# A change to a kernel

A Trainium2 kernel in raw Bass. Each change is traced through the code before it is run; then its result is given, and at the end why.

## The inputs

The reference program's inputs, by name, type and shape:

~~~text
L0_attn_x: float32 [1, 1024, 256]
L0_attn_Wq: float32 [256, 256]
L0_attn_bq: float32 [256]
L0_attn_Wk: float32 [256, 256]
L0_attn_bk: float32 [256]
L0_attn_Wv: float32 [256, 256]
L0_attn_bv: float32 [256]
L0_attn_Wo: float32 [256, 256]
L0_attn_bo: float32 [256]
L0_ffn_gate_w: float32 [16, 256]
L0_ffn_gate_b: float32 [16]
L0_ffn_w1: float32 [16, 176, 256]
L0_ffn_b1: float32 [16, 176]
L0_ffn_w2: float32 [16, 256, 176]
L0_ffn_b2: float32 [16, 256]
L0_ffn_w3: float32 [16, 176, 256]
L0_ffn_b3: float32 [16, 176]
L0_ffn_ws1: float32 [352, 256]
L0_ffn_bs1: float32 [352]
L0_ffn_ws2: float32 [256, 352]
L0_ffn_bs2: float32 [256]
L0_ffn_ws3: float32 [352, 256]
L0_ffn_bs3: float32 [352]
L1_attn_W_qkv: float32 [256, 3072]
L1_attn_W_out: float32 [2048, 256]
L1_attn_s: float32 [1, 8, 4]
L1_ffn_ln1_w: float32 [256]
L1_ffn_ln2_w: float32 [256]
L1_ffn_Wq: float32 [256, 256]
L1_ffn_Wk: float32 [256, 256]
L1_ffn_Wv: float32 [256, 256]
L1_ffn_Wo: float32 [256, 256]
L1_ffn_A: float32 [256, 16]
L1_ffn_B: float32 [16, 1024]
L1_ffn_W_in_base: float32 [1024, 256]
L1_ffn_W_up_base: float32 [1024, 256]
L1_ffn_W_down: float32 [256, 1024]
L2_attn_Wq: float32 [2048, 256]
L2_attn_Wk: float32 [2048, 256]
L2_attn_Wv: float32 [2048, 256]
L2_attn_Wg: float32 [2048, 256]
L2_attn_Wo: float32 [256, 2048]
L2_attn_Ws1: float32 [16, 256]
L2_attn_Ws2: float32 [1024, 16]
L2_attn_bs2: float32 [1024]
L2_attn_g_norm_weight: float32 [128]
L2_ffn_gate: float32 [256, 32]
L2_ffn_gate_up_proj: float32 [32, 256, 192]
L2_ffn_down_proj: float32 [32, 96, 256]
L3_attn_Wq: float32 [256, 256]
L3_attn_Wv: float32 [256, 256]
L3_attn_Wg: float32 [256, 256]
L3_attn_Wo: float32 [256, 256]
L3_attn_beta: float32 [16]
L3_attn_ln_g: float32 [256]
L3_attn_ln_b: float32 [256]
L3_ffn_gate_weight: float32 [16, 256]
L3_ffn_expert_bias: float32 [16]
L3_ffn_gate_proj: float32 [16, 128, 256]
L3_ffn_up_proj: float32 [16, 128, 256]
L3_ffn_down_proj: float32 [16, 256, 128]
L3_ffn_shared_gate: float32 [128, 256]
L3_ffn_shared_up: float32 [128, 256]
L3_ffn_shared_down: float32 [256, 128]
~~~

## The kernel

This version passes the check below. Parts that the changes do not touch are left out, as marked.

~~~python
import numpy as np
import concourse.bass as bass
from concourse import mybir
from contextlib import ExitStack
F32 = mybir.dt.float32
F32R = mybir.dt.float32r
BF16 = mybir.dt.bfloat16
ALU = mybir.AluOpType
ACT = mybir.ActivationFunctionType
AX = mybir.AxisListType
P = 128
T = 1024
D = 256
DC = D // P
HALF = 512
NH = T // HALF
# ... lines 17 to 23 left out
class Core:
    def __init__(self, nc, ctx):
        self.nc = nc
        self.pair = [ctx.enter_context(nc.psum_tensor(f"bank{i}", [P, 2, HALF], F32)) for i in range(4)]
        self.bank = [self.pair[i // 2][:, i % 2, :] for i in range(8)]
        sb = lambda name, shape, dt=F32: ctx.enter_context(nc.sbuf_tensor(name, shape, dt))
# ... lines 30 to 37 left out
        self.ident_b = sb("ident_b", [P, P], BF16)
        self.eps5 = sb("eps5", [P, 1])
        self.eps6 = sb("eps6", [P, 1])
    def pool_copy(self, pool, dst, src):
        one = self.ones_r[:, 0:1].bitcast(F32)
        for _ in range(len(src.shape) - 2):
            one = one.unsqueeze(1)
# ... lines 45 to 55 stand in the diff
            act.dma_start(core.ident[:, :], consts[:, C_IDENT:C_IDENT + P]).then_inc(c_loaded, 16)
            act.wait_ge(c_loaded, 32)
        @block.gpsimd
        def _(pool):
            pool.memset(core.eps5[:, :], 1e-5).then_inc(made, 1)
            pool.memset(core.eps6[:, :], 1e-6).then_inc(made, 1)
            pool.wait_ge(c_loaded, 32)
            pool.tensor_scalar(core.zero_r[:, :], core.ident[:, :], 0.0, None, ALU.mult).then_inc(made, 1)
            pool.tensor_scalar(core.ones_r[:, :], core.ident[:, :], 0.0, 1.0, ALU.mult, ALU.add).then_inc(made, 1)
            pool.tensor_copy(core.ident_b[:, :], core.ident[:, :]).then_inc(made, 1)
# ... lines 66 to 72 stand in the diff
            sp.wait_ge(stored, 16)
def norm(nc, core, name, src, center, eps, dst=None, gain=None, split=True, shift=None, sync=None, gpsimd=None,
         tensor=None, room=None):
    dst = core.xn if dst is None else dst
    with ExitStack() as ctx:
        sem = lambda n: nc.alloc_semaphore(f"{name}_{n}")
        sb = lambda n, shape, dt=F32: ctx.enter_context(nc.sbuf_tensor(f"{name}_{n}", shape, dt))
        mean_ready, xc_ready, sq_ready, var_ready, std_ready = map(sem, ("mean", "xc", "sq", "var", "std"))
        rstd_ready, spread, xn_ready, hi_ready, lo_ready, scaled = map(
            sem, ("rstd", "spread", "xn", "hi", "lo", "scaled"))
        root_loaded = sem("root_loaded")
        sq = sb("sq", [P, DC, T]) if room is None else room[:, 0:DC, :]
        std = sb("std", [P, TB])
# ... lines 86 to 97 stand in the diff
                for c in range(DC):
                    mm = pe.matmul(core.bank[2 + t // HB][:, t % HB:t % HB + 1], sq[:, c, t * P:(t + 1) * P],
                                   core.mean_w[:, 0:1], start=c == 0, stop=c == DC - 1)
                return mm
            def spread_inverse(h):
                pe.wait_ge(rstd_ready, h + 1)
                for b in range(HB):
# ... lines 105 to 128 left out
        def _(dve):
# ... lines 130 to 149 left out
            if shift is not None:
                dve.wait_ge(xn_ready, DC)
                for c in range(DC):
                    dve.tensor_scalar(dst[:, c, half(0)], dst[:, c, half(0)], gain[:, c:c + 1],
                                      shift[:, c:c + 1], ALU.mult, ALU.add).then_inc(scaled, 1)
            scale(1)
            if shift is not None:
                dve.wait_ge(xn_ready, 2 * DC)
                for c in range(DC):
                    dve.tensor_scalar(dst[:, c, half(1)], dst[:, c, half(1)], gain[:, c:c + 1],
                                      shift[:, c:c + 1], ALU.mult, ALU.add).then_inc(scaled, 1)
            if split and gain is None:
                for h in range(NH):
                    dve.wait_ge(hi_ready, DC * (h + 1))
                    dve.tensor_tensor(core.xl[:, 1, half(h)], dst[:, 1, half(h)],
                                      core.xh[:, 1, half(h)].bitcast(F32), ALU.subtract).then_inc(lo_ready, 1)
            if split and gain is not None:
                for n in range(DC * NH):
                    h, c = n // DC, n % DC
                    dve.wait_ge(hi_ready, n + 1)
                    dve.scalar_tensor_tensor(core.xl[:, c, half(h)], dst[:, c, half(h)], gain[:, c:c + 1],
                                             core.xh[:, c, half(h)].bitcast(F32), ALU.mult,
                                             ALU.subtract).then_inc(lo_ready, 1)
        @block.gpsimd
        def _(pool):
            if gpsimd is not None:
                gpsimd(pool)
            if split and gain is None:
                for h in range(NH):
                    pool.wait_ge(hi_ready, DC * h + 1)
                    pool.tensor_tensor(core.xl[:, 0, half(h)], dst[:, 0, half(h)],
                                       core.xh[:, 0, half(h)].bitcast(F32), ALU.subtract).then_inc(lo_ready, 1)
        @block.scalar
        def _(act):
            act.activation(root[:, :], eps[:, :], ACT.Sqrt).then_inc(root_loaded, 1)
            for n in range(DC * NH):
                h, c = n // DC, n % DC
                if center:
                    act.wait_ge(xc_ready, n + 1)
                act.activation(sq[:, c, half(h)], xc[:, c, half(h)], ACT.Square).then_inc(sq_ready, 1)
            for h in range(NH):
                act.wait_ge(var_ready, h + 1)
                act.activation(std[:, h * HB:(h + 1) * HB], core.bank[2 + h][:, 0:HB], ACT.Sqrt,
                               bias=eps[:, :]).then_inc(std_ready, 1)
            if split:
                for h in range(NH):
                    for c in range(DC):
                        act.wait_ge(xn_ready, DC * h + c + 1)
                        act.activation(core.xh[:, c, half(h)], dst[:, c, half(h)], ACT.Copy,
# ... lines 199 to 205 stand in the diff
                for c in range(DC):
                    act.activation(core.xh[:, c, half(h)], core.xn[:, c, half(h)], ACT.Copy,
                                   scale=gain[:, c:c + 1]).then_inc(hi_ready, 1)
        @block.vector
        def _(dve):
            for h in range(NH):
                for c in range(DC):
                    dve.wait_ge(hi_ready, DC * h + c + 1)
                    dve.scalar_tensor_tensor(core.xl[:, c, half(h)], core.xn[:, c, half(h)], gain[:, c:c + 1],
                                             core.xh[:, c, half(h)].bitcast(F32), ALU.mult,
                                             ALU.subtract).then_inc(lo_ready, 1)
# ... lines 217 to 228 left out
def moe(nc, core, name, w_dram, n_chunks, n_ahead, kind=None, E=16, top_k=0, gate_w=None, bias_row=None, sel_w=None,
# ... lines 230 to 234 left out
    with ExitStack() as ctx:
        sem = lambda n: nc.alloc_semaphore(f"{name}_{n}")
        sb = lambda n, shape, dt=F32: ctx.enter_context(nc.sbuf_tensor(f"{name}_{n}", shape, dt))
# ... lines 238 to 254 left out
        if routed:
            gate_in, bias_in, sel_in, b2_in = map(sem, ("gate_in", "bias_in", "sel_in", "b2_in"))
            logits_ready, shifted, exp_ready, cw_ready, chain, made, sel_ready = map(
                sem, ("lg", "sh", "ex", "cw", "chain", "made", "sel_ready"))
# ... lines 259 to 307 left out
        def first_split(pool):
            if routed:
                pool.memset(parts[:, :, :], 0.0).then_inc(made, 1)
                pool.wait_ge(made, 1)
                pool.memset(parts[:, :, 96:97], 1.0).then_inc(made, 1)
# ... lines 313 to 316 left out
                if t % (TB // NH) == 0:
                    pe.wait_ge(normed, DC * (t // (TB // NH) + 1))
                for c in range(DC):
                    mm = pe.matmul(logits[:, t, :], core.xn[:, c, t * P:(t + 1) * P], gw[:, c, :],
                                   start=c == 0, stop=c == DC - 1)
            mm.then_inc(logits_ready, 1)
        if routed:
# ... lines 324 to 330 stand in the diff
            with eng.Fori(0, (n_chunks - n_ahead) // 2) as i:
                for j in range(2):
                    body(i * 2 + (n_ahead + j), i + (n_ahead + j) // 2, (n_ahead + j) % 2)
        def plain(c):
            return not routed or (isinstance(c, int) and c < first)
        @block.sync
        def _(sp):
            def load_next(c, i, slot):
                if isinstance(c, int) and c < 2:
                    return
                sp.wait_ge(raw_free, c - 1)
                load(sp, c, slot)
            chunks(sp, load_next)
        @block.gpsimd
        def _(pool):
            def split(c, i, slot):
                if not isinstance(c, int) or c >= 2:
                    pool.wait_ge(y_done, c * 2 - 2)
                if not isinstance(c, int) or c:
                    split_weights(pool, c, i, slot)
                if routed and isinstance(c, int) and c == 1:
                    pool.wait_ge(sel_in, 16)
                    pool.tensor_copy(sel[:, :], sel_raw[:, :]).then_inc(sel_ready, 1)
                    if b2_dram is not None:
                        pool.wait_ge(b2_in, 16)
                        core.pool_copy(pool, b2h[:, :], b2[:, :]).then_inc(b2_split, 1)
                        pool.wait_ge(b2_split, 1)
                        pool.tensor_tensor(b2l[:, :], b2[:, :], b2h[:, :].bitcast(F32),
                                           ALU.subtract).then_inc(b2_split, 1)
            chunks(pool, split)
# ... lines 361 to 474 left out
        def _(dve):
# ... lines 476 to 522 left out
            def weigh():
# ... lines 524 to 532 left out
                dve.wait_ge(made, 2)
# ... lines 534 to 604 left out
def decay_attention(nc, core, w_dram, cols_dram, before):
    with ExitStack() as outer:
        sbo = lambda n, shape, dt=F32: outer.enter_context(nc.sbuf_tensor(f"l3a_{n}", shape, dt))
# ... lines 608 to 614 left out
        with ExitStack() as ctx:
            sem = lambda n: nc.alloc_semaphore(f"l3a_{n}")
            raw = ctx.enter_context(nc.sbuf_tensor("l3a_raw", [P, DC, 4 * D], F32))
            states = ctx.enter_context(nc.sbuf_tensor("l3a_states", [P, DC, T], F32))
            w_in = [sem(f"w_in{j}") for j in range(4)]
            hi, lo, cols_in, lam_ready, v_ready, q_ready, g_ready = map(
                sem, ("hi", "lo", "cols", "lam", "v", "q", "g"))
# ... lines 622 to 629 left out
            def low(pool, j):
                part = srcs[j][0]
                pool.wait_ge(hi, j + 1)
                pool.tensor_tensor(wl[:, :, part], raw[:, :, part], wh[:, :, part].bitcast(F32),
                                   ALU.subtract).then_inc(lo, 1)
            def first_splits(pool):
                for j in range(AHEAD):
                    part = srcs[j][0]
                    pool.wait_ge(w_in[j], 16)
# ... lines 639 to 645 stand in the diff
                    part = srcs[j][0]
                    act.wait_ge(w_in[j], 16)
                    act.activation(wh[:, :, part], raw[:, :, part], ACT.Copy).then_inc(hi, 1)
                act.wait_ge(cols_in, 16)
                act.activation(lam[:, :], cols[:, 0, :], ACT.Sigmoid).then_inc(lam_ready, 1)
                for n in range(DC * NH):
                    m, h = n // NH, n % NH
                    act.wait_ge(g_ready, n + 1)
                    act.activation(gate[:, m, half(h)], core.bank[4 + n][:, :], ACT.Silu).then_inc(gate_ready, 1)
            @block.gpsimd
# ... lines 656 to 661 stand in the diff
                    for n in range(DC * NH):
                        m, h = n // NH, n % NH
                        w = slice(part + m * P, part + (m + 1) * P)
                        gemm3(pe, core.bank[banks(n)][:, :], [wh[:, k, w] for k in range(DC)],
                              [wl[:, k, w] for k in range(DC)], [core.xh[:, k, half(h)] for k in range(DC)],
                              [core.xl[:, k, half(h)] for k in range(DC)]).then_inc(ready, 1)
                pe.wait_ge(lo, 1)
                project(V, lambda n: n, v_ready)
                pe.wait_ge(lo, 2)
                project(Q, lambda n: 4 + n, q_ready)
                pe.wait_ge(lo, 3)
                pe.wait_ge(y_ready, DC * NH)
                project(G, lambda n: 4 + n, g_ready)
            @block.vector
            def _(dve):
                dve.wait_ge(lam_ready, 1)
                for n in range(DC * NH):
                    m, h = n // NH, n % NH
                    dve.wait_ge(v_ready, n + 1)
                    if h:
                        dve.wait_ge(state_ready, n)
                    dve.tensor_tensor_scan(states[:, m, half(h)], lam[:, m:m + 1].to_broadcast([P, HALF]),
                                           core.bank[n][:, :],
                                           states[:, m, HALF - 1:HALF] if h else 0.0,
                                           ALU.mult, ALU.add).then_inc(state_ready, 1)
                for n in range(DC * NH):
                    m, h = n // NH, n % NH
                    dve.wait_ge(q_ready, n + 1)
                    dve.wait_ge(state_ready, n + 1)
                    dve.tensor_tensor(y[:, m, half(h)], core.bank[4 + n][:, :], states[:, m, half(h)],
                                      ALU.mult).then_inc(y_ready, 1)
        norm(nc, core, "l3a_ln", y, True, core.eps5, dst=y, gain=cols[:, 1, :], shift=cols[:, 2, :], split=False)
# ... lines 694 to 700 stand in the diff
                    for c in range(DC):
                        dve.tensor_tensor(y[:, c, half(h)], y[:, c, half(h)], gate[:, c, half(h)],
                                          ALU.mult).then_inc(yg, 1)
                    for c in range(DC):
                        dve.wait_ge(yh, DC * h + c + 1)
                        dve.tensor_tensor(core.xl[:, c, half(h)], y[:, c, half(h)], core.xh[:, c, half(h)].bitcast(F32),
                                          ALU.subtract).then_inc(yl, 1)
                add_banks(dve, core, out_ready, added)
            @block.scalar
            def _(act):
                for h in range(NH):
                    for c in range(DC):
                        act.wait_ge(yg, DC * h + c + 1)
                        act.activation(core.xh[:, c, half(h)], y[:, c, half(h)], ACT.Copy).then_inc(yh, 1)
            @block.tensor
            def _(pe):
                for h in range(NH):
                    pe.wait_ge(yl, DC * (h + 1))
                    for m in range(DC):
                        w = slice(O + m * P, O + (m + 1) * P)
                        gemm3(pe, core.bank[DC * h + m][:, :], [wh[:, k, w] for k in range(DC)],
                              [wl[:, k, w] for k in range(DC)], [core.xh[:, k, half(h)] for k in range(DC)],
                              [core.xl[:, k, half(h)] for k in range(DC)]).then_inc(out_ready, 1)
# ... lines 724 to 729 left out
def project(nc, core, name, n_chunks, w_dram, tables, out, biases, v_w, v_bias, v_out, v_heads, v_dim,
# ... lines 731 to 734 left out
    with ExitStack() as ctx:
        sem = lambda n: nc.alloc_semaphore(f"{name}_{n}")
        sb = lambda n, shape, dt=F32: ctx.enter_context(nc.sbuf_tensor(f"{name}_{n}", shape, dt))
# ... lines 738 to 771 left out
        def first_splits(pool):
            for c in range(AHEAD):
                pool.wait_ge(w_in[c], 16)
                core.pool_copy(pool, wh[:, c, :], raw[:, c, 0:WC]).then_inc(w_hi, 1)
                pool.wait_ge(w_hi, c + 1)
                pool.tensor_tensor(wl[:, c, :], raw[:, c, 0:WC], wh[:, c, :].bitcast(F32),
                                   ALU.subtract).then_inc(w_split, 1)
            pool.wait_ge(w_split, AHEAD)
            pool.sem_inc(raw_free, AHEAD)
# ... lines 781 to 787 stand in the diff
            with eng.Fori(0, ROUNDS) as i:
                for slot in range(SLOTS):
                    body(i * SLOTS + slot, i, slot)
        def with_splits_ahead(eng, split, body):
            if ROUNDS > 1:
                with eng.Fori(0, ROUNDS - 1) as i:
                    for slot in range(SLOTS):
                        ahead = slot + 2
                        split(i * SLOTS + ahead, i + ahead // SLOTS, ahead % SLOTS)
                        body(i * SLOTS + slot, i, slot)
            for c in range(n_chunks - SLOTS, n_chunks):
                if c + 2 < n_chunks:
                    split(c + 2, ROUNDS - 1, (c + 2) % SLOTS)
# ... lines 801 to 813 left out
        def _(sp):
            if ROUNDS > 1:
                with sp.Fori(0, ROUNDS - 1) as i:
                    for slot in range(SLOTS):
                        c = i * SLOTS + (SLOTS + slot)
                        sp.wait_ge(raw_free, i * SLOTS + (slot + 1))
                        sp.dma_start(raw[:, slot, :], w_dram[c]).then_inc(w_in[slot], 16)
            if sync is not None:
                sync(sp, written)
        @block.gpsimd
        def _(pool):
            pool.sem_inc(sin_done, 2)
            def times_sin(c, i, slot):
                for h in range(NH):
                    k = c * 2 + h
                    pool.wait_ge(out_done, k + 7)
                    pool.wait_ge(swapped, k * 2 + 2)
                    pool.tensor_tensor(t2[:, h, :], swap[:, h, :], tab[:, 1, half(h)],
                                       ALU.mult).then_inc(sin_done, 1)
            if rope:
                pool.wait_ge(tab_in, 16)
                with_splits_ahead(pool, lambda c, i, slot: split_low(pool, c, i, slot), times_sin)
            if gpsimd is not None:
                gpsimd(pool, written)
# ... lines 838 to 860 left out
        def _(act):
            def evacuate(c, i, slot):
                act.wait_ge(w_split, c + 1)
                for h in range(NH):
# ... lines 865 to 867 left out
                    if rope:
                        act.wait_ge(sin_done, k + 1)
                        for lo in (0, 64):
                            dst, src = swap[lo:lo + 64, h, :], bank[64 - lo:P - lo, :]
                            if biases is None:
                                act.activation(dst, src, ACT.Copy).then_inc(swapped, 1)
                            else:
                                act.activation(dst, src, ACT.Identity, bias=column(bcol, lo, lo + 64, c, 1)
# ... lines 876 to 941 left out
def attend_causal(nc, core, name, qk, v, scale, masks_dram, before, sync, gpsimd):
# ... lines 943 to 955 left out
    after = [[] for _ in range(len(steps) + 6)]
# ... lines 957 to 976 left out
    after = [[e for k in ("A", "MP", "DR") for e in es if e[0] in k] for es in after]
# ... lines 978 to 988 left out
    with ExitStack() as ctx:
        sem = lambda n: nc.alloc_semaphore(f"{name}_{n}")
        sb = lambda n, shape, dt=F32: ctx.enter_context(nc.sbuf_tensor(f"{name}_{n}", shape, dt))
        c_in, made, hi, lo = sem("c_in"), sem("made"), sem("hi"), (sem("lo0"), sem("lo1"))
        lo_again, rounded = sem("lo_again"), sem("rounded")
# ... lines 994 to 1019 left out
        def first_low(dve, written):
            low(dve, 0, lo[0])
        def constants(pool):
            pool.memset(put[:, :, :, :].bitcast(F32), 0.0).then_inc(made, 1)
            pool.wait_ge(made, 1)
            columns = core.ident[:, :].rearrange("p (n v u) -> p v u n", v=4, u=2)
            for kind, places in enumerate(PLACES):
                rows = put[:, kind, :, :].rearrange("p v (u n) -> p v u n", u=2)
                for s in places:
                    pool.tensor_scalar(rows[:, :, :, 16 * s:16 * s + 16], columns, 1.0, None,
                                       ALU.mult).then_inc(made, 1)
            pool.tensor_tensor(one_row[:, :], core.ident[:, 48:49], core.ident[:, 112:113], ALU.add).then_inc(made, 1)
        def masks(pool, written):
            low(pool, 1, lo_again)
            pool.memset(mpos[:, :, :, :].bitcast(F32), 0.0).then_inc(made, 1)
            pool.wait_ge(c_in, 16)
            pool.tensor_copy(mk[:, :, :], mk_raw[:, :, :]).then_inc(made, 1)
            pool.tensor_scalar(nident[:, :], core.ident[:, :], -1.0, None, ALU.mult).then_inc(made, 1)
        before(constants, sync=masks_in, gpsimd=masks, scalar=first_high, vector=first_low)
        qt = sb("qt", [P, 2 * SLOTS, T], F32R)
        kt = sb("kt", [P, 2 * SLOTS, T], F32R)
        mseg = sb("mseg", [P, 2, 4, 4, 2])
        prob = sb("prob", [P, NP, HALF])
        ou = sb("ou", [P, 2, HALF])
# ... lines 1044 to 1050 stand in the diff
            return ring[use[key] % 2]
        def wait_spare(pe, key):
            if key in FIRST:
                if FIRST.index(key) >= 2:
                    pe.wait_ge(rounded, FIRST.index(key) - 1)
                return
            u = use[key] - 2
# ... lines 1058 to 1075 left out
        def _(sp):
            sync(sp)
        @block.gpsimd
        def _(pool):
            for c in range(2, 4):
                low(pool, c, lo[1])
            gpsimd(pool)
        @block.tensor
        def _(pe):
            def mask(pe, out, kind, c, u):
                rows = slice(64 * u, 64 * u + 64)
                return pe.matmul(out, mk[rows, kind, c * P:(c + 1) * P], mk[rows, kind, 2 * P:2 * P + 64], start=False,
                                 stop=c == 1, tile_position=(64 * u, 0))
            def place(i, c):
# ... lines 1090 to 1095 stand in the diff
                    pe.matmul(ps[:, t, :], put[:, 2 * c, i % 4, :], HI[g][:, c, half(t)], start=True, stop=False)
                    mm = pe.matmul(ps[:, t, :], put[:, 2 * c + 1, i % 4, :], LO[g][:, c, half(t)], start=False,
                                   stop=True)
                mm.then_inc(first_placed if ("P", i, c) in FIRST else a_ready, 1)
            def maxima(x):
                w = visits[x][0]
                Q, h = UNITS[w]
# ... lines 1103 to 1307 left out
def attend_window(nc, core, name, qk, k_dram, v, scale, groups, spread_dram, masks_dram, sink, before, sync, gpsimd):
# ... lines 1309 to 1323 left out
    BAND = P + 64
# ... lines 1325 to 1351 left out
    with ExitStack() as ctx:
        sem = lambda n: nc.alloc_semaphore(f"{name}_{n}")
        sb = lambda n, shape, dt=F32: ctx.enter_context(nc.sbuf_tensor(f"{name}_{n}", shape, dt))
        c_in, kn_in, prep, keys_out = sem("c_in"), sem("kn_in"), sem("prep"), sem("keys_out")
# ... lines 1356 to 1393 left out
        def constants(pool, written):
            pool.wait_ge(c_in, 64)
            pool.tensor_scalar(mk[:, :, :], mk_raw[:, :, :], 1.0, None, ALU.mult).then_inc(prep, 1)
            pool.tensor_scalar(mk_rows[:, :], mk_rows_raw, 1.0, None, ALU.mult).then_inc(prep, 1)
            pool.memset(mpos[:, :, :].bitcast(F32), 0.0).then_inc(prep, 1)
            pool.tensor_scalar(sk8[:, :], sk[:, :], 1.0 / scale, None, ALU.mult).then_inc(prep, 1)
            pool.tensor_scalar(nident[:, :], core.ident[:, :], -1.0, None, ALU.mult).then_inc(prep, 1)
# ... lines 1401 to 1407 left out
        before(sync=first_in, gpsimd=constants, vector=first_keys)
# ... lines 1409 to 1414 left out
        ql = sb("ql", [P, 2, PER, T], F32R)
        k1 = sb("k1", [P, PER, T], F32R)
        QA = (core.xh, core.xl)
        st_k = qk[:, NQ + 3, :]
        slot_of = [stage[:, x, :] for x in range(2)] + [prob[:, x, :] for x in range(10)] + [qk[:, NQ + 2, half(x)] for x in range(2)]
        sum_of = [qk[:, NQ, :], qk[:, NQ + 1, :], core.xn[:, 0, :]]
        sum_of = [m.rearrange("p (a q) -> p a q", a=PER) for m in sum_of]
# ... lines 1422 to 1428 stand in the diff
            return n * len(SEGS) + (k if n else FIRST.index(k)) + 1
        def rows_of(n, kind="M"):
            return PER * (n + (n > 0 or kind == "N"))
        def steps_of(n, kind="M"):
            return 2 * (n + (n > 0 or kind == "N"))
        def wait_spare(pe, key):
            u = use[key] - 2
# ... lines 1436 to 1453 left out
        def _(sp):
# ... lines 1455 to 1466 left out
            for n in range(BATCHES):
                G = n // 4 + 1
                if n % 4 in (1, 2) and G < groups:
                    keys(G, n % 4 - 1)
                if n + 2 < BATCHES:
                    queries(n + 2)
            sp.wait_ge(kn_steps, 4 * groups)
# ... lines 1474 to 1479 stand in the diff
            for a in range(PER):
                queries_low(pool, 0, a)
            for n in range(BATCHES):
                for i, (h, kb) in enumerate(TILES):
                    if not kb:
                        continue
                    for a in range(PER):
# ... lines 1487 to 1499 left out
        def _(pe):
            def maxima(n, k):
# ... lines 1502 to 1511 left out
                lo, hi = masked(k)
                for a in range(PER):
                    mm = pe.matmul(ps[:, a, :], QA[n % 2][HI[a], a, qb * P:(qb + 1) * P],
                                   kn[HI[a], G % 2, a, half(s)], start=True, stop=lo >= hi, tile_position=(64 * a, 0))
                if lo >= hi:
# ... lines 1517 to 1520 left out
            def mask_maxima(n, k):
                qb, s = SEGS[k]
                lo, hi = masked(k)
                if lo >= hi:
                    return
                ps = spare(("A", n, k))
                for c in range((lo - (qb + 1) * P + BAND) // 64, 3):
# ... lines 1528 to 1543 left out
            def scores(n, i, a):
# ... lines 1545 to 1562 left out
                lo, hi = max(kb * P, h * HALF), min(kb * P + BAND, (h + 1) * HALF)
                pe.matmul(bank[:, :], kn[:, G % 2, a, keys], QA[n % 2][:, a, half(h)], start=True, stop=False)
                mm = pe.matmul(bank[:, :], k1[:, a, keys], ql[:, n % 2, a, half(h)], start=False, stop=lo >= hi)
                if lo < hi:
                    mm = pe.matmul(bank[:, lo - h * HALF:hi - h * HALF], core.ident_b[:, :],
                                   mk[:, 0, lo - kb * P:hi - kb * P], start=False, stop=True)
# ... lines 1569 to 1600 left out
                ps = spare(("R", n))
                for b in range(TB):
                    mm = pe.transpose(ps[:, b // 4, (b % 4) * P:(b % 4 + 1) * P],
                                      rx[:, b, :, :].rearrange("p a d -> p (a d)"), core.ident[:, :])
                mm.then_inc(a_ready, 1)
            def visit(n, ks):
                for k in ks:
# ... lines 1608 to 1613 stand in the diff
            for n in range(BATCHES + 1):
                for j in range(len(TILES) // 2):
                    pairs = list(segments(n, j)) if n + 1 < BATCHES else []
                    if j == 0 and 0 < n and (n % 4 == 0 or n == BATCHES):
                        values(n - 1, 7)
                    if n < BATCHES:
                        for i in (2 * j, 2 * j + 1):
# ... lines 1621 to 1642 left out
        def _(act):
# ... lines 1644 to 1666 left out
            def sink_weights(n):
                act.wait_ge(m_steps, steps_of(n, "N") + 2)
                if n >= 2:
                    act.wait_ge(r_steps, 2 * (n - 2) + 1)
                for a in range(PER):
                    act.activation(esink[:, n % 2, a, :], mpos[:, a, 0:TB].bitcast(F32), ACT.Exp,
                                   bias=sk[:, n * PER + a:n * PER + a + 1], scale=-scale).then_inc(sinks, 1)
# ... lines 1674 to 1679 stand in the diff
            queries_high(1)
            for n in range(BATCHES + 1):
                for j in range(len(TILES) // 2):
                    if n and j == 1:
                        take_products(n - 1, 1)
                    if n < BATCHES and j == 5:
                        take_products(n, 0)
# ... lines 1687 to 1706 left out
        def _(dve):
# ... lines 1708 to 1750 left out
                for_sink = esink[:, n % 2, :, :].rearrange("p a (h b) -> p h b a", h=NH)
                dve.tensor_tensor(den[:, :, :].rearrange("p (h b) a -> p h b a", h=NH), got[:, :, :, :, 0], for_sink,
                                  ALU.add).then_inc(r_steps, 1)
                dve.wait_ge(r_steps, 2 * n + 1)
                dve.reciprocal(den[:, :, :], den[:, :, :]).then_inc(r_steps, 1)
            def scale_products(n):
                dve.wait_ge(a_ready, use["R", n] + 1)
# ... lines 1758 to 1763 stand in the diff
            row_maxima(0)
            max_rows(0)
            for n in range(BATCHES + 1):
                G = n // 4 + 1
                for j in range(len(TILES) // 2):
                    if n + 1 < BATCHES and j == 7:
                        row_maxima(n + 1)
# ... lines 1771 to 1792 left out
def out_product(nc, core, name, on, n_chunks, w_dram, bias, dst, add_x, before, room=None):
    with ExitStack() as ctx:
        sem = lambda n: nc.alloc_semaphore(f"{name}_{n}")
        sb = lambda n, shape, dt=F32: ctx.enter_context(nc.sbuf_tensor(f"{name}_{n}", shape, dt))
# ... lines 1797 to 1816 left out
            if bias is not None:
                sp.dma_start(bc[:, :], bias).then_inc(b_in, 16)
        def first_splits(pool):
            for c in range(SLOTS):
                split_weights(pool, c, 0, c)
            if bias is not None:
                pool.wait_ge(b_in, 16)
# ... lines 1824 to 1830 stand in the diff
            if n_chunks > 4:
                with eng.Fori(0, (n_chunks - 4) // 2) as i:
                    for slot in range(2):
                        body(i * 2 + (2 + slot), i + 1, slot)
            for c in range(n_chunks - 2, n_chunks):
                body(c, c // 2, c % 2)
        if n_chunks > SLOTS:
            @block.sync
            def _(sp):
                with sp.Fori(0, (n_chunks - SLOTS) // SLOTS) as i:
                    for slot in range(SLOTS):
                        c = i * SLOTS + (SLOTS + slot)
                        sp.wait_ge(raw_free, i * SLOTS + (slot + 1))
                        sp.dma_start(raw[:, slot, :], w_dram[c]).then_inc(w_in[slot], 16)
            @block.gpsimd
            def _(pool):
                with pool.Fori(0, (n_chunks - SLOTS) // SLOTS) as i:
                    for slot in range(SLOTS):
                        c = i * SLOTS + (SLOTS + slot)
                        pool.wait_ge(y_done, i * SLOTS + (slot + 1))
                        split_weights(pool, c, i + 1, slot)
        @block.scalar
        def _(act):
            def high(c, i, slot):
                if not isinstance(c, int) or c >= 2:
                    act.wait_ge(y_done, c - 1)
                src = on[:, c:c + 1, :] if isinstance(c, int) else on[:, bass.ds(c, 1), :]
                for h in range(NH):
                    act.activation(oh[:, slot, half(h)], src[:, :, half(h)].rearrange("p a t -> p (a t)"),
                                   ACT.Copy).then_inc(oh_ready, 1)
            chunks(act, high)
# ... lines 1862 to 1882 left out
        def _(pe):
            def product(c, i, slot):
                w_slot = c % SLOTS if isinstance(c, int) else slot
                pe.wait_ge(w_split, c * 2 + 2)
                begin, end = isinstance(c, int) and c == 0, isinstance(c, int) and c == n_chunks - 1
                for h in range(NH):
                    pe.wait_ge(ol_ready, c * 2 + (h + 1))
                    for m in range(DC):
                        for n, (w, x) in enumerate(((wh, oh), (wl, oh), (wh, ol))):
                            mm = pe.matmul(core.bank[DC * h + m][:, :], w[:, w_slot, m * P:(m + 1) * P],
                                           x[:, slot, half(h)], start=begin and n == 0, stop=end and n == 2,
                                           skip_group_check=True)
                    if end:
                        mm.then_inc(y_half, 1)
                if not end:
                    mm.then_inc(y_done, 1)
            chunks(pe, product)
def state_attention(nc, core, a):
# ... lines 1901 to 1923 left out
    bank_of, nth, emptying, before = {}, {}, {}, {}
# ... lines 1925 to 1935 left out
    with ExitStack() as ctx:
        sem = lambda n: nc.alloc_semaphore("l2a_" + n)
        sb = lambda n, shape, dt=F32: ctx.enter_context(nc.sbuf_tensor("l2a_" + n, shape, dt))
# ... lines 1939 to 1982 left out
        ogh = sb("ogh", [P, 2, T], F32R)
        ogl = sb("ogl", [P, 2, T], F32R)
        mx = sb("mx", [P, TB, 2])
        rs = sb("rs", [P, TB, 2])
        ss = sb("ss", [P, TB, 2])
        norm_f = sb("norm_f", [P, TB, 2])
        root_col = sb("root_col", [P, 1])
# ... lines 1990 to 1996 stand in the diff
            eng.wait_ge(full[bank_of[key]], nth[key])
        def wait_emptied(eng, key):
            b, n = emptying[key]
            eng.wait_ge(emptied[b], n)
        def frees(key):
            return emptied[emptying[key][0]]
        def opens(pe, key):
# ... lines 2004 to 2754 left out
        before=lambda **ahead: norm(nc, core, "n3f", core.x, True, core.eps5, **ahead))
# ... lines 2756 to 2760 left out
        before=lambda **ahead: norm(nc, core, "n2f", core.x, True, core.eps5, **ahead))
# ... lines 2762 to 2765 left out
def small_attention(nc, core, name, a, key, on, dst, tables, v_bias, add_x, before, added=None):
# ... lines 2767 to 2792 left out
def layer1_mlp(nc, core, a):
    with nc.sbuf_tensor("l1f_gains", [P, 2, DC], F32) as gains:
# ... lines 2795 to 2798 left out
        with nc.sbuf_tensor("a2_on", [P, 4, T], F32) as on:
            attn = on[:, 0:DC, :]
            with nc.sbuf_tensor("l1f_r", [P, DC, T], F32) as r:
                norm(nc, core, "n1f", core.x, True, core.eps5, dst=r, split=False, sync=load_gains)
                small_attention(nc, core, "a2", a, "l1f", on, attn, None, None, False,
                                lambda **ahead: norm(nc, core, "n1r", r, False, core.eps6, gain=gains[:, 0, :], **ahead),
# ... lines 2805 to 2809 left out
def low_rank(nc, core, attn, a_dram, z_h, z_l, sync, gpsimd):
    with ExitStack() as ctx:
        sem = lambda n: nc.alloc_semaphore("lr_" + n)
        sb = lambda n, shape, dt=F32: ctx.enter_context(nc.sbuf_tensor("lr_" + n, shape, dt))
        a_in, split, at_ready, ah_ready, tanh_ready, z_ready, zh_ready, zl_ready = map(
            sem, ("a", "sp", "at", "ah", "th", "z", "zh", "zl"))
        aw = sb("aw", [P, DC, P])
        awh = sb("awh", [P, DC, P], F32R)
# ... lines 2818 to 2824 stand in the diff
            sync(sp)
        @block.gpsimd
        def _(pool):
            gpsimd(pool)
        @block.tensor
        def _(pe):
            pe.wait_ge(a_in, 16)
            for h in range(NH):
                for c in range(DC):
                    mm = pe.matmul(core.bank[h][:, :], aw[:, c, :], attn[:, c, half(h)], start=c == 0, stop=c == DC - 1)
                mm.then_inc(at_ready, 1)
            pe.wait_ge(split, 2)
            for h in range(NH):
                gemm3(pe, core.bank[2 + h][:, :], [awh[:, k, :] for k in range(DC)], [awl[:, k, :] for k in range(DC)],
                      [core.xh[:, k, half(h)] for k in range(DC)],
                      [core.xl[:, k, half(h)] for k in range(DC)]).then_inc(ah_ready, 1)
        @block.scalar
        def _(act):
            for h in range(NH):
                act.wait_ge(at_ready, h + 1)
                act.activation(th[:, half(h)], core.bank[h][:, :], ACT.Tanh).then_inc(tanh_ready, 1)
            for h in range(NH):
                act.wait_ge(z_ready, h + 1)
                act.activation(z_h[:, half(h)], z[:, half(h)], ACT.Copy).then_inc(zh_ready, 1)
        @block.vector
        def _(dve):
            dve.wait_ge(a_in, 16)
            dve.tensor_copy(awh[:, :, :], aw[:, :, :]).then_inc(split, 1)
            dve.wait_ge(split, 1)
            dve.tensor_tensor(awl[:, :, :], aw[:, :, :], awh[:, :, :].bitcast(F32), ALU.subtract).then_inc(split, 1)
            for h in range(NH):
                dve.wait_ge(tanh_ready, h + 1)
                dve.wait_ge(ah_ready, h + 1)
                dve.scalar_tensor_tensor(z[:, half(h)], th[:, half(h)], 0.1, core.bank[2 + h][:, :], ALU.mult,
                                         ALU.mult).then_inc(z_ready, 1)
            for h in range(NH):
                dve.wait_ge(zh_ready, h + 1)
                dve.tensor_tensor(z_l[:, half(h)], z[:, half(h)], z_h[:, half(h)].bitcast(F32),
                                  ALU.subtract).then_inc(zl_ready, 1)
def layer0(nc, core, a):
    moe(nc, core, "f0", a["l0_w"], 25, 5, "softmax_bias", 16, 6, a["l0_gate"], a["l0_gbias"], a["sel16"], a["l0_b2"], 3,
        before=lambda **ahead: norm(nc, core, "n0f", core.x, True, core.eps5, **ahead))
def program(nc, a, stages=("0a", "0f", "1a", "1f", "2a", "2f", "3")):
    with ExitStack() as ctx:
        core = Core(nc, ctx)
# ... lines 2870 to 3058 left out
~~~

## The check

Each version is built for the chip and then run in the instruction-level simulator with its race detector on. The run must end, and the outputs must be finite and agree with the reference within bounds. A version can fail by a data race, a semaphore race, a deadlock, NaN or inf, wrong values, a read of memory that it has not written, or a refusal by the build. The simulator fills memory that was never written with NaN and refuses most reads of bytes that still belong to an earlier tile. The race detector takes semaphore waits and drains, with what follows from them, as order. Queue order serves between TensorE's matmuls and transposes, except in the row-tile case below; on another engine it does not order a compute instruction's write after an earlier compute instruction's read, whatever the distance. It also counts as data races, when nothing orders them, two engines on one PSUM bank and 32-partition quadrant, reads included; two matmuls from different row tiles of one tiling mode into one bank and quadrant; and two Pool instructions in which different Q7 cores both read or both write the same 16 partitions, the cores being counted from each operand's start partition. A wait on an engine's compute instruction covers its earlier compute instructions. Most reads of SBUF or PSUM bytes last written under another tensor's name are refused, padding included.

## Change 1, to the kernel above

~~~diff
--- before.py
+++ after.py
@@ -45,11 +45,12 @@
         return pool.tensor_tensor(dst, src, one.to_broadcast(list(src.shape)), ALU.mult)
 def load_inputs(nc, core, x_in, consts):
     x_loaded, c_loaded, made = map(nc.alloc_semaphore, ("x_loaded", "c_loaded", "c_made"))
-    with nc.Block() as block:
+    with nc.Block(no_gpsimd_drain=True) as block:
         @block.sync
         def _(sp):
             sp.dma_start(core.x[:, :, :], x_in).then_inc(x_loaded, 16)
             sp.wait_ge(x_loaded, 16)
+            sp.wait_ge(made, 5)
         @block.scalar
         def _(act):
             act.dma_start(core.mean_w[:, :], consts[:, C_ONES:C_ONES + P]).then_inc(c_loaded, 16)
@@ -66,7 +67,7 @@
             pool.wait_ge(made, 5)
 def store_output(nc, core, out):
     stored = nc.alloc_semaphore("stored")
-    with nc.Block() as block:
+    with nc.Block(no_gpsimd_drain=True) as block:
         @block.sync
         def _(sp):
             sp.dma_start(out, core.x[:, :, :]).then_inc(stored, 16)
@@ -86,12 +87,14 @@
         rstd = sb("rstdv", [P, TB])
         root = sb("root", [P, 1])
         xc = (sb("xc_b", [P, DC, T]) if room is None else room[:, DC:2 * DC, :]) if center else src
-        block = ctx.enter_context(nc.Block())
+        block = ctx.enter_context(nc.Block(no_gpsimd_drain=True))
         HB = TB // NH
-        if sync is not None:
-            @block.sync
-            def _(sp):
+        @block.sync
+        def _(sp):
+            if sync is not None:
                 sync(sp)
+            if split and gain is None:
+                sp.wait_ge(lo_ready, DC * NH)
         @block.tensor
         def _(pe):
             def sum_squares(t):
@@ -199,7 +202,7 @@
                                        scale=1.0 if gain is None else gain[:, c:c + 1]).then_inc(hi_ready, 1)
 def resplit(nc, core, name, gain):
     hi_ready, lo_ready = nc.alloc_semaphore(f"{name}_hi"), nc.alloc_semaphore(f"{name}_lo")
-    with nc.Block() as block:
+    with nc.Block(no_gpsimd_drain=True) as block:
         @block.scalar
         def _(act):
             for h in range(NH):
@@ -324,7 +327,7 @@
             before(sync=first_loads, gpsimd=first_split, tensor=router)
         else:
             before(sync=first_loads, gpsimd=first_split)
-        block = ctx.enter_context(nc.Block())
+        block = ctx.enter_context(nc.Block(no_gpsimd_drain=True))
         def chunks(eng, body):
             for c in range(n_ahead):
                 body(c, c // 2, c % 2)
@@ -639,7 +642,7 @@
                     core.pool_copy(pool, wh[:, :, part], raw[:, :, part]).then_inc(hi, 1)
                     low(pool, j)
             before(sync=first_loads, gpsimd=first_splits)
-            block = ctx.enter_context(nc.Block())
+            block = ctx.enter_context(nc.Block(no_gpsimd_drain=True))
             @block.scalar
             def _(act):
                 for j in range(AHEAD, 4):
@@ -656,6 +659,9 @@
             def _(pool):
                 for j in range(AHEAD, 4):
                     low(pool, j)
+            @block.sync
+            def _(sp):
+                sp.wait_ge(lo, 4)
             @block.tensor
             def _(pe):
                 def project(part, banks, ready):
@@ -694,7 +700,7 @@
         with ExitStack() as ctx:
             sem = lambda n: nc.alloc_semaphore(f"l3o_{n}")
             yg, yh, yl, out_ready, added = map(sem, ("yg", "yh", "yl", "out", "add"))
-            block = ctx.enter_context(nc.Block())
+            block = ctx.enter_context(nc.Block(no_gpsimd_drain=True))
             @block.vector
             def _(dve):
                 for h in range(NH):
@@ -781,7 +787,7 @@
             if fill is not None:
                 pool.memset(fill, 1.0).then_inc(filled, 1)
         before(sync=first_loads, gpsimd=first_splits)
-        block = ctx.enter_context(nc.Block())
+        block = ctx.enter_context(nc.Block(no_gpsimd_drain=True))
         def written(eng, c):
             eng.wait_ge(out_done, 2 * c + 10)
         def chunks(eng, body):
@@ -1044,7 +1050,7 @@
         den = sb("den", [P, 4, 4])
         rx = sb("rx", [P, 4, 4, 32])
         ring = (core.pair[0], core.pair[3])
-        block = ctx.enter_context(nc.Block())
+        block = ctx.enter_context(nc.Block(no_gpsimd_drain=True))
         def spare(key):
             if key in FIRST:
                 return core.pair[1 + FIRST.index(key) % 2]
@@ -1090,6 +1096,10 @@
                 g = i // 4
                 wait_spare(pe, ("P", i, c))
                 ps = spare(("P", i, c))
+                if (i, c) == (0, 0):
+                    pe.wait_ge(made, 11)
+                if (i, c) == (0, 1):
+                    pe.wait_ge(lo_again, 1)
                 if g:
                     pe.wait_ge(lo[1], c + 1)
                 for t in range(NH):
@@ -1422,7 +1432,7 @@
         rx = core.xn[:, 1, :].rearrange("p (t a d) -> p t a d", t=TB, a=PER)
         ones = core.ones_r[:, 0:32].bitcast(F32)
         ring = (core.pair[0], core.pair[3])
-        block = ctx.enter_context(nc.Block())
+        block = ctx.enter_context(nc.Block(no_gpsimd_drain=True))
         def spare(key):
             return ring[use[key] % 2]
         def reads(n, k):
@@ -1474,6 +1484,7 @@
             sync(sp)
         @block.gpsimd
         def _(pool):
+            pool.wait_ge(prep, 5)
             for a in range(PER):
                 one = core.ones_r[MR[a], 0:1].bitcast(F32).to_broadcast([64, T])
                 pool.tensor_tensor(k1[MR[a], a, :], one, one, ALU.mult).then_inc(k1_ones, 1)
@@ -1608,6 +1619,7 @@
                     maxima(n, k)
                 for k in ks:
                     mask_maxima(n, k)
+            pe.wait_ge(prep, 5)
             for ks in HEAD:
                 visit(0, ks)
             max_rows(0)
@@ -1674,6 +1686,7 @@
             def take_products(n, h):
                 act.wait_ge(av_done, ROWS * n + (h + 1) * 16)
                 act.activation(qk[:, n, half(h)], core.bank[5][:, :], ACT.Copy).then_inc(ou_done, 1)
+            act.wait_ge(prep, 5)
             first_queries_high()
             keys_again(0)
             act.activation(k1[HI[1], 1, :], kn[HI[1], 0, 1, :].bitcast(F32), ACT.Copy).then_inc(k1_dve, 1)
@@ -1758,6 +1771,7 @@
                 dve.wait_ge(ou_done, 2 * n + 2)
                 dve.tensor_tensor(qk[:, n, :], qk[:, n, :], spare(("R", n))[:, :, :].rearrange("p h q -> p (h q)"),
                                   ALU.mult).then_inc(on_done, 1)
+            dve.wait_ge(prep, 5)
             for ks in HEAD:
                 for k in ks:
                     maxima(0, k)
@@ -1824,7 +1838,7 @@
         before(sync=first_loads, gpsimd=first_splits)
         oh = sb("ohi", [P, 2, T], F32R)
         ol = sb("olo", [P, 2, T], F32R)
-        block = ctx.enter_context(nc.Block())
+        block = ctx.enter_context(nc.Block(no_gpsimd_drain=True))
         def chunks(eng, body):
             for c in range(2):
                 body(c, 0, c)
@@ -1990,7 +2004,7 @@
         oke = core.xn[:, 0, :]
         qv = core.xn[:, 1, :]
         slots_raw = og[:, 0:4, :, :].rearrange("p t a d -> p (t a d)")
-        block = ctx.enter_context(nc.Block())
+        block = ctx.enter_context(nc.Block(no_gpsimd_drain=True))
         def bank(key):
             return core.bank[bank_of[key]]
         def wait_full(eng, key):
@@ -2818,7 +2832,7 @@
         awl = sb("awl", [P, DC, P], F32R)
         th = sb("th", [P, T])
         z = sb("zf", [P, T])
-        block = ctx.enter_context(nc.Block())
+        block = ctx.enter_context(nc.Block(no_gpsimd_drain=True))
         @block.sync
         def _(sp):
             sp.dma_start(aw[:, :, :], a_dram).then_inc(a_in, 16)
~~~

### Trace

1. Hunks in order.
- load_inputs: Block loses its GpSimd drain; SP gains `sp.wait_ge(made, 5)`.
- store_output: drain dropped.
- norm: drain dropped; the SP body becomes unconditional, with `sp.wait_ge(lo_ready, DC * NH)` for split without gain.
- resplit, moe: drain dropped.
- decay_attention: two drains dropped; SP gains `sp.wait_ge(lo, 4)` in the first block.
- project: drain dropped.
- attend_causal: drain dropped; `place` gains `made` 11 at (0,0) and `lo_again` 1 at (0,1).
- attend_window: drain dropped; Pool, PE, ACT and DVE each gain `wait_ge(prep, 5)`.
- out_product, state_attention, low_rank: drain dropped.
No shape, buffer or bank moves. The question each time is which Pool access lacked any wait but the drain at block end.

2. load_inputs. Pool increments `made` for eps5, eps6, zero_r, ones_r and ident_b: five. Pool's own `pool.wait_ge(made, 5)` stays, and SP now reaches 5 as well. SP waits x_loaded, Pool and ACT wait c_loaded 32. No cycle exists, and 5 is the total, so all five writes are complete before the block closes.

3. store_output and resplit. The first prints only an SP DMA, and `sp.wait_ge(stored, 16)` stays. The second has ACT and DVE bodies. Neither shows Pool work to lose.

4. norm, split, gain None. `lo_ready` gets DVE increments for h=0,1 (c=1) and Pool increments for h=0,1 (c=0): 2+2 = 4 = DC*NH. Could SP pass 4 before Pool's last subtract? No: 4 is the maximum. Since `gpsimd(pool)` runs earlier on the same queue, a wait on the last Pool subtract also covers the callback's instructions. Could SP block? `sync(sp)` runs first, so the loads that Pool's callback needs are issued before SP stops. Pool's hi_ready waits are 1 and 3, fed by ACT's four increments. That ends.

5. norm with gain, or split=False. Pool then runs only the callback, so its work leaves the block without an SP wait. DVE makes all of xl for gain (`n` from 0 to 3). What remains is the callback's output, which must be ordered before its consumer; steps 6 to 11 take those callbacks.

6. moe. `first_split` zeroes parts (made 1), waits 1, then writes column 96 (made 2). DVE has `dve.wait_ge(made, 2)` in `weigh`. Layer 0's call uses norm n0f with no gain, so step 4 covers it too. In the main block the sel copy increments sel_ready and the b2 split increments b2_split twice; their waits are in left-out lines. Pool's reuse of a slot follows `pool.wait_ge(y_done, c * 2 - 2)`, untouched. The body of split_weights is not printed.

7. decay_attention. `first_splits` calls low for j below AHEAD, and the block's Pool body for AHEAD to 3; each adds one to lo, total 4. PE waits only 1, 2 and 3, so without the drain the fourth subtract (the O columns of wl) and its read of raw would be open when raw is freed. The new `sp.wait_ge(lo, 4)` is exactly that one. Its feed: Pool waits hi j+1, ACT supplies hi after w_in[j]; nothing waits on SP. The later l3o block reads wl after this. l3a_ln has split=False and no callback, so Pool does nothing there, and l3o prints no Pool body.

8. project. `first_splits` waits w_hi c+1 before each subtract and then w_split AHEAD before `pool.sem_inc(raw_free, AHEAD)`, so these writes finish on Pool's own queue. ACT has `act.wait_ge(w_split, c + 1)`. times_sin writes t2 and increments sin_done; a next trip waits `out_done, k + 7`. Who waits for the last sin_done? ACT's wait is k+1 against an initial 2, so it trails; the reader of t2 is in left-out lines, yet t2 feeds the rotated output, so a DVE sum has to consume it. The fill memset increments `filled`; no waiter on it is printed. That stays a residue, most relevant for n1r, which has a gain and so no SP wait.

9. attend_causal. Count `made`: put memset 1, the placing copies, one_row 1, then mpos, mk, nident 3. The copies depend on PLACES, which is not printed. Four kinds exist (`put[:, 2 * c + 1, ...]`); a three-term product with hi, lo, hi for one side and hi, hi, lo for the other gives hi twice and lo once per side: 6. Then 1+6+1+3 = 11, matching the constant. Is 11 reachable? masks waits c_in 16, loaded by masks_in in the earlier block, so no cycle. Does place(0,0) come before PE's first read of mk or nident? PE places operands before any maxima can use qt and kt, and DVE's mpos work follows PE output. For c=0 LO comes from first_low on DVE. For c=1 it comes from `low(pool, 1, lo_again)`, and (0,1) waits lo_again 1, incremented once; later PE trips follow in queue order. Chunks 2 and 3 retain `lo[1]`, c+1. Pool's low 1 precedes mpos on the queue, so nothing else of its project block is left open after made 11.

10. attend_window. `constants` increments prep for mk, mk_rows, mpos, sk8 and nident: five, the last being nident. All four compute engines wait 5 before their first work, so mk and nident on PE, mpos on DVE, sk on ACT are ordered; a wait on nident covers earlier Pool instructions. Can Pool wait on itself safely? The constants were issued in the previous block after c_in 64, so 5 arrives. SP gets no such wait. Could an SP DMA overwrite a source that constants still reads? Its lines up to 1466 and the allocations near 1409 are left out; the visible SP calls load keys and queries of later batches. Whether prep has other increments is equally unseen.

11. The rest. out_product: weights reach PE by `w_split, c * 2 + 2`, with the last chunk waited for, so Pool's final split is complete before PE's last product. The bias step is left out. low_rank prints only `gpsimd(pool)`, and its own split runs on DVE. state_attention is nearly all left out; it uses full and emptied counts per bank.

12. Legality: waits are ordinary sequencer instructions on engines with bodies; decay_attention's first block prints no other `@block.sync`. In norm the SP body may be empty, as when sync is None and gain is given; a body issuing nothing is no operand question.

13. Weighing. Every printed Pool write whose only order was the drain has a new wait with a matching total: 5, 4, 4, 11, 1, 5. The riskiest access is PE's read of put, mk and the c=1 low part in attend_causal, closed by `pe.wait_ge(made, 11)` and `pe.wait_ge(lo_again, 1)`. If something fails, a data race from the fill write or an unprinted Pool write in state_attention is likeliest. The forecast is a pass.

Verdict before the run: it passes the check (chance of passing: 73 in 100).

### Result

The version passed the check. It also gave the right result on a Trainium2 chip.

## Why change 1 passed

A near version failed with a data race:

~~~text
RaceCondition: Single-core race (core 0)
READ(a0h_l2) without proper synchronization with prior op WRITE(a0h_l2) which is Pool instruction #36, but this READ is only synchronized with Pool instructions through #35.
Prior Instruction I-271 :  PL TensorTensor wait:S[a0h_hi]>=2 out=[dt.float32r@a0h_l2_set+1024:[[2048, 128], [1, 1024]]] in=[dt.float32@a0_on_set+1024:[[4096, 128], [1, 1024]], dt.float32@a0h_h2_set+1024:[[2048, 128], [1, 1024]]] op=AluOpType.subtract  update:S[a0h_lo_again]++1
[cut]
~~~

From that version to this one:

~~~diff
--- before.py
+++ after.py
@@ -660,4 +660,7 @@
                 for j in range(AHEAD, 4):
                     low(pool, j)
+            @block.sync
+            def _(sp):
+                sp.wait_ge(lo, 4)
             @block.tensor
             def _(pe):
@@ -1094,4 +1097,8 @@
                 wait_spare(pe, ("P", i, c))
                 ps = spare(("P", i, c))
+                if (i, c) == (0, 0):
+                    pe.wait_ge(made, 11)
+                if (i, c) == (0, 1):
+                    pe.wait_ge(lo_again, 1)
                 if g:
                     pe.wait_ge(lo[1], c + 1)
@@ -1478,4 +1485,5 @@
         @block.gpsimd
         def _(pool):
+            pool.wait_ge(prep, 5)
             for a in range(PER):
                 one = core.ones_r[MR[a], 0:1].bitcast(F32).to_broadcast([64, T])
@@ -1612,4 +1620,5 @@
                 for k in ks:
                     mask_maxima(n, k)
+            pe.wait_ge(prep, 5)
             for ks in HEAD:
                 visit(0, ks)
@@ -1678,4 +1687,5 @@
                 act.wait_ge(av_done, ROWS * n + (h + 1) * 16)
                 act.activation(qk[:, n, half(h)], core.bank[5][:, :], ACT.Copy).then_inc(ou_done, 1)
+            act.wait_ge(prep, 5)
             first_queries_high()
             keys_again(0)
@@ -1762,4 +1772,5 @@
                 dve.tensor_tensor(qk[:, n, :], qk[:, n, :], spare(("R", n))[:, :, :].rearrange("p h q -> p (h q)"),
                                   ALU.mult).then_inc(on_done, 1)
+            dve.wait_ge(prep, 5)
             for ks in HEAD:
                 for k in ks:
~~~

With the GpSimd drain gone from the end of each Block, a Pool write that no engine, Pool included, waits for is still open when the next Block's engines read it. That is the rule as the message applies it: order comes from a semaphore wait or a drain, and a Block end without the drain gives none for a Pool write that nothing has waited for.

The most exposed place is `place` in `attend_causal`. In `masks`, `low(pool, 1, lo_again)` makes the c=1 low part on Pool in the earlier Block, and PE reads it through `LO[g][:, c, half(t)]` with g=0, where `if g:` skips the wait on `lo[1]`. The line that waits for that write itself is `pe.wait_ge(lo_again, 1)` at `(0, 1)`.

The near version lacks it. Its message names the Pool subtract I-271, which writes `a0h_l2_set` from offset 1024 and updates `S[a0h_lo_again]++1`; a later READ of `a0h_l2` was covered only through Pool instruction #35, the write being #36. The reading engine is cut; it is likely PE's matmul in `place`. The wait on `made` at 11 would cover the same write as well if 11 is the full count, since `low` precedes mpos, mk and nident on Pool's queue and a wait covers earlier instructions.

The trace in hindsight. The forecast was right. Step 9 decided it: it tied `lo_again` to the c=1 low part and found the wait before PE's read, which is the near version's race. Recounted: `lo_ready` 4, `lo` 4, `prep` 5 and load_inputs' `made` 5 agree with the printed increments.

The 6 copies in step 9 were fitted to the constant 11, since PLACES is left out; printed increments give 1 + copies + 1 + 3. Steps 6, 8, 10 and 11 rested partly on left-out lines (sel and b2 waits, the reader of t2, `filled`, SP's loads, `state_attention`). The pass settles these for the checker: 11 is reached, and no unprinted Pool write was left open.

To carry over. When a Block's GpSimd drain is removed, list each Pool read and write made in it, callbacks included, and find for each an explicit Pool drain before the Block end, or a semaphore wait on that instruction or a later Pool compute instruction: by the engine that reads or overwrites the bytes next, by an engine whose later increment that one waits for, or, before the Block end, by an engine that the Block end still orders. Check especially the first trip, where a guard such as `if g:` skips the usual wait.
